# A change to a kernel

A Trainium2 kernel in raw Bass. Each change is traced through the code before it is run; then its result is given, and at the end why.

## The inputs

From the reference program:

~~~python
kernel_name = 'mk_cond_resid_d4_seqx_r2_0bb943'
~~~

The reference program's inputs, by name, type and shape:

~~~text
x: float32 [8, 512, 512]
fside_BxSxS_0: float32 [8, 512, 512]
itok_B_18_1004: int32 [8]
itok_B_0_5: int32 [8]
itok_B_0_8: int32 [8]
itok_B_0_3: int32 [8]
L0_cond_Wq: float32 [512, 512]
L0_cond_bq: float32 [512]
L0_cond_Wk: float32 [512, 512]
L0_cond_bk: float32 [512]
L0_cond_Wv: float32 [512, 512]
L0_cond_bv: float32 [512]
L0_cond_Wo: float32 [512, 512]
L0_cond_bo: float32 [512]
L0_cond_b_prev: float32 [1, 1, 512]
L0_cond_b_self: float32 [1, 1, 512]
L1_cond_braak_embed: float32 [6, 512]
L2_cond_W1: float32 [10, 512, 128]
L2_cond_b1: float32 [10, 128]
L2_cond_W2: float32 [10, 128, 512]
L2_cond_b2: float32 [10, 512]
L2_cond_gamma: float32 [10, 512]
L2_cond_beta: float32 [10, 512]
L3_cond_lora_A: float32 [4, 16, 512]
L3_cond_lora_B: float32 [4, 512, 16]
L3_cond_lang_embed: float32 [4, 512]
~~~

## The kernel

This version passes the check below. Parts that the changes do not touch are left out, as marked.

~~~python
from contextlib import ExitStack
import concourse.bass as bass
from concourse import mybir
F32 = mybir.dt.float32
F16 = mybir.dt.float16
I32 = mybir.dt.int32
ALU = mybir.AluOpType
ACT = mybir.ActivationFunctionType
AX_X = mybir.AxisListType.X
B, S, D = 8, 512, 512
H, DH = 16, 32
P = 128
NT = S // P
ND = D // P
NG, NJ = H // 4, 4
# ... lines 16 to 18 left out
EPS = 1e-5
# ... lines 20 to 25 left out
LOW_ROW = 32
NROWS = LOW_ROW + H
# ... lines 28 to 55 stand in the diff
        if maxima:
# ... lines 57 to 66 stand in the diff
        uses[bank].append(step)
    n = m = 0
    for step in order_mid(False, True):
        if step[0] == "MROW":
            give(2, step)
        elif step[0] in ("IN", "Q", "K", "KS", "VS", "V", "SROW"):
# ... lines 73 to 77 left out
    for g in range(NG):
        give(3, ("SELF", g))
    for g in range(NG):
# ... lines 81 to 83 left out
        for k in range(NT):
            give(4, ("ST", g, k, 0))
# ... lines 86 to 92 stand in the diff
        if step[0] in ring:
            give(ring[step[0]][step[1] % 2], step)
    for step in order_mid(True, False):
        if step[0] != "NORM":
            give(2, step)
# ... lines 98 to 103 stand in the diff
    with ctx:
        def sb(name, shape, dt=F32):
            return ctx.enter_context(nc.sbuf_tensor(name, shape, dt))
        def sem(name):
            return ctx.enter_context(nc.semaphore(name))
        ident = sb("ident", [P, P])
        w_hi = sb("w_hi", [P, 4, ND, D], F16)
        w_lo = sb("w_lo", [P, 4, ND, D], F16)
# ... lines 112 to 119 left out
        tiles_in = sb("tiles_in", [P, NT, D])
        xT = sb("xT", [P, 2, ND, S], F16)
        fT = sb("fT", [P, 2, ND, S], F16)
# ... lines 123 to 127 left out
        V = sb("V", [P, NT, D])
# ... lines 129 to 137 left out
        x1 = sb("x1", [P, NT, D])
# ... lines 139 to 147 left out
        st = sb("st", [P, 2, 8])
# ... lines 149 to 153 left out
        gr = sb("gr", [P, D])
        br = sb("br", [P, D])
# ... lines 156 to 172 left out
        mask16 = half[0:B, 0, 0, :]
        mask_dram = nc.dram_tensor("mask_rows", (B, S), F16, kind="Internal").ap()
        lone = {k: ctx.enter_context(nc.psum_tensor(f"bank{k}", [P, 512], F32)) for k in range(4)}
        pair = {k: ctx.enter_context(nc.psum_tensor(f"banks{k}", [P, 2, 512], F32)) for k in (4, 6)}
        full = {k: sem(f"full{k}") for k in USES}
        free = {k: sem(f"free{k}") for k in USES}
        def bank(step):
            k = WHERE[step][0]
# ... lines 181 to 193 stand in the diff
            return free[WHERE[step][0]]
        vec_in = sem("vec_in")
# ... lines 196 to 210 left out
        tile_in = [sem(f"tile_in{n}") for n in range(NT)]
        in_hi = sem("in_hi")
        qk_hi = sem("qk_hi")
        qk_lo = sem("qk_lo")
# ... lines 215 to 240 left out
        xb_done = sem("xb_done")
        xg_done = sem("xg_done")
        mean_done = sem("mean_done")
        sq_done = sem("sq_done")
        newton = sem("newton")
# ... lines 246 to 253 stand in the diff
                wait_full(eng, ("PV", g), i)
            else:
# ... lines 256 to 258 left out
        def hi_lo(eng, out_ap, left, right, close, fresh=True):
# ... lines 260 to 267 left out
        def _(eng):
# ... lines 269 to 272 left out
            eng.affine_select(out=ident[:, :], in_=ident[:, :], compare_op=ALU.not_equal, fill=1.0,
                              base=0, pattern=[[-1, P]], channel_multiplier=1).then_inc(sel_ready, 1)
            for n, low in enumerate((0, LOW_ROW)):
                for g in range(NG):
                    v = head_rows32[:, g, :].rearrange("h (j d) -> h j d", j=NJ)
                    eng.wait_ge(sel_ready, 1 + NG * n + g)
                    eng.affine_select(out=v, in_=v, compare_op=ALU.not_equal, fill=1.0 / RS, base=-g - low,
                                      pattern=[[-NG, NJ], [0, DH]], channel_multiplier=1).then_inc(sel_ready, 1)
            eng.wait_ge(sel_ready, 1 + 2 * NG)
            eng.iota(kpos, pattern=[[1, S]], base=0, channel_multiplier=0,
                     allow_small_or_imprecise_dtypes=True).then_inc(sel_ready, 1)
            def mid(tail, head, i):
                b = i + 1 if tail else i
# ... lines 286 to 292 stand in the diff
                    elif step[0] == "X2T":
                        t = step[1]
                        if t >= 2:
                            wait_read(eng, ("ADP", t - 2), i)
                        else:
                            wait_used(eng, NSTEP - 1, i)
                        if t == 0:
                            eng.wait_ge(par_in, i * 96 + 96)
# ... lines 301 to 316 stand in the diff
                    eng.tensor_tensor(x1[:, t, :], x1[:, t, :], bo_rows[:, :], ALU.add).then_inc(x_bo, 1)
            eng.wait_ge(vec_in, 6 * 16)
            mid(False, True, 0)
# ... lines 320 to 327 stand in the diff
        def _(eng):
            for n, (v, r) in enumerate(((bq, bq), (bk, bk), (bv, bv), (b_self, b_self), (b_prev, b_prev))):
                flat = v if len(v.shape) == 1 else v.rearrange("a c n -> (a c n)")
                eng.dma_start(vecs[4 * n:4 * n + 4, :], flat.rearrange("(t p) -> t p", p=P)).then_inc(vec_in, 16)
            eng.dma_start(bo_rows[:, :], bo.rearrange("(a n) -> a n", a=1).to_broadcast([P, D])).then_inc(vec_in, 16)
            eng.dma_start(idx[:, 0:B], stage_.rearrange("(a n) -> a n", a=1)).then_inc(idx_in, 16)
            eng.dma_start(idx[:, B:2 * B], lang_.rearrange("(a n) -> a n", a=1)).then_inc(idx_in, 16)
            eng.dma_start(idx[:, 2 * B:3 * B], rlang_.rearrange("(a n) -> a n", a=1)).then_inc(idx_in, 16)
# ... lines 336 to 345 left out
            def load_tile(n, b):
                src = x if n < NT else f
                t = n % NT
                if isinstance(b, int):
                    rows = src[b, t * P:(t + 1) * P, :]
                else:
                    rows = src[bass.ds(b, 1), t * P:(t + 1) * P, :].rearrange("a p n -> (a p) n")
                eng.dma_start(tiles_in[:, t, :], rows).then_inc(tile_in[t], 16)
            def whole(src, b):
                if isinstance(b, int):
                    return src[b].rearrange("(t p) n -> p t n", p=P)
                return src[bass.ds(b, 1), :, :].rearrange("a (t p) n -> p (a t) n", p=P)
# ... lines 358 to 369 stand in the diff
                            else:
                                eng.wait_ge(rows_ready, 5 + H)
# ... lines 372 to 378 stand in the diff
                                    eng.dma_start(KQ[r * DH:(r + 1) * DH, j, g, :, :],
                                                  half[j * DH:(j + 1) * DH, g % 2, parts, :]
                                                  ).then_inc(stacked[g], 16)
                    elif step[0] == "MROW":
# ... lines 383 to 385 left out
                    elif step[0] == "LORA":
                        t = step[1]
                        wait_read(eng, step, i)
                        if isinstance(i, int):
# ... lines 390 to 396 stand in the diff
                rlang = eng.value_load(idx[0:1, bass.ds(i + 2 * B, 1)], min_val=0, max_val=RLANGS - 1)
                wait_read(eng, ("MROW",), i)
                eng.dma_start(x1[:, :, :], whole(x, i)).then_inc(x_in, 16)
# ... lines 400 to 409 left out
                eng.dma_start(w2[:, :], W2[bass.ds(lang, 1), :, :].rearrange("a p n -> (a p) n")).then_inc(par_in, 16)
                eng.dma_start(b1c[:, :], b1[bass.ds(lang, 1), :].rearrange("a (p o) -> (a p) o", o=1)
# ... lines 412 to 458 stand in the diff
                                       scale=1.0 / WS if k else SCALE / WS).then_inc(read(step), 1)
                    elif kind == "VS":
                        wait_full(eng, step, b)
                        eng.activation(vsT[:, step[1], :], bank(step)[:, :], ACT.Copy, scale=1.0 / WS
                                       ).then_inc(read(step), 1)
                    elif kind == "V":
                        wait_full(eng, step, b)
                        eng.activation(V[:, step[1], :], bank(step)[:, :], ACT.Copy, scale=1.0 / WS
                                       ).then_inc(read(step), 1)
                    elif kind == "SMAX":
                        _, g, u = step
# ... lines 470 to 516 left out
            def attention(i):
                wait_read(eng, ("MROW",), i)
                for n in range(NSTEP):
# ... lines 520 to 522 left out
                    for u in range(2):
                        step = ("ST", g, k, u)
                        wait_full(eng, step, i)
                        eng.activation(big[:, n % 2, 2 * u:2 * u + 2, :], bank(step)[:, :, :], ACT.Exp
                                       ).then_inc(read(step), 1)
                    if k == 2 and g >= 1:
                        att_half(g - 1, i)
                wait_full(eng, ("PREPB",), i)
                eng.activation(lowB[0:RANK, :], lone[2][0:RANK, :], ACT.Copy).then_inc(read(("PREPB",)), 1)
# ... lines 532 to 542 stand in the diff
                    elif kind == "WO":
                        wait_read(eng, ("PREPA",), i)
                        wait_read(eng, step, i)
                        if t >= 2:
                            wait_full(eng, ("X1T", t - 2), i)
                        eng.activation(q1[:, t % 2, :], x1[:, t, :], ACT.Identity, bias=ecol[:, t:t + 1]
                                       ).then_inc(q1_done, 1)
                    elif kind == "S1":
                        eng.wait_ge(max1, i * NT + t + 1)
                        if t >= 2:
                            wait_full(eng, ("P1T", t - 2), i)
                        eng.activation(p1[:, t % 2, :], bank(step)[:, :], ACT.Exp, bias=nmax[:, t % 2:t % 2 + 1],
                                       accum_out=rsum[:, t % 2:t % 2 + 1]).then_inc(read(step), 1)
                    elif kind == "P1T":
                        wait_full(eng, step, i)
                        if t >= 2:
# ... lines 559 to 571 stand in the diff
            eng.memset(KQ[MASK_ROW:P, :, :, 1, :], BIG).then_inc(rows_ready, 1)
            eng.memset(KQ[MASK_ROW:P, :, :, 0, :], 1.0).then_inc(rows_ready, 1)
# ... lines 574 to 585 left out
            eng.tensor_scalar(mask16, kpos, lens_f[:, 0:1], -BIG, ALU.is_ge, ALU.mult).then_inc(mask_made, 1)
            for n in range(4):
                eng.wait_ge(w_hi_done, n + 1)
                eng.scalar_tensor_tensor(out=w_lo[:, n, :, :], in0=stage32[n % 2], scalar=WS, in1=w_hi[:, n, :, :],
                                         op0=ALU.mult, op1=ALU.subtract).then_inc(w_lo_done, 1)
                if n == 1:
                    eng.wait_ge(cols_full, 1)
                    eng.tensor_copy(cols[:, :], lone[0][:, 0:20]).then_inc(cols_done, 1)
                    eng.wait_ge(cols_done, 1)
                    eng.wait_ge(bias_full, 3)
                    eng.tensor_tensor(t2[:, 0:4], lone[1][:, 0:4], cols[:, 0:4], ALU.add).then_inc(cols_done, 1)
                    eng.tensor_tensor(bias_k[:, :], lone[1][:, 4:8], cols[:, 4:8], ALU.add).then_inc(bias_done, 1)
                    eng.tensor_tensor(t2[:, 4:8], lone[1][:, 8:12], cols[:, 4:8], ALU.add).then_inc(cols_done, 1)
                    eng.wait_ge(cols_done, 3)
                    eng.tensor_scalar(bias_q[:, :], t2[:, 0:4], SCALE, None, ALU.mult).then_inc(bias_done, 1)
# ... lines 601 to 617 stand in the diff
                        if g >= 2:
                            eng.wait_ge(stacked[g - 2], b * DMAS_PER_STACK + DMAS_PER_STACK)
                        elif tail:
                            eng.wait_ge(stacked[NG - 2 + g], i * DMAS_PER_STACK + DMAS_PER_STACK)
                        eng.tensor_copy(half[:, g % 2, 0 if k else 2, :], qk32[:, 2 if k else g % 2, :]
                                        ).then_inc(qk_hi, 1)
                    elif kind == "KS":
                        g = step[1]
                        wait_full(eng, step, b)
                        if g >= 1:
                            wait_full(eng, ("SELF", g - 1), b)
                        elif tail:
                            wait_full(eng, ("SELF", NG - 1), i)
                        eng.scalar_tensor_tensor(out=prod[:, :], in0=bank(step)[:, :], scalar=bias_ks[:, g:g + 1],
                                                 in1=qk32[:, g % 2, :], op0=ALU.add, op1=ALU.mult
                                                 ).then_inc(read(step), 1)
                    elif kind == "SMAX":
                        _, g, u = step
                        t, q = divmod(u, 2)
                        wait_full(eng, step, b)
                        eng.tensor_reduce(nmx[:, t, 2 * q * NG + g:2 * q * NG + g + NG + 1:NG],
                                          bank(step)[:, :, :], AX_X, ALU.max, negate=True).then_inc(max_done, 1)
                    elif kind == "MROW":
                        wait_full(eng, step, b)
# ... lines 642 to 647 stand in the diff
                        eng.tensor_tensor(self2[:, 1, :], shift[:, :], bank(step)[0:H, :], ALU.subtract
                                          ).then_inc(read(step), 1)
                        eng.tensor_tensor(self2[:, 0, :], shift[:, :], self2[:, 0, :], ALU.subtract
                                          ).then_inc(self_diff, 2)
                    elif kind == "SROW":
                        wait_full(eng, step, b)
                        eng.wait_ge(self_exp, b + 1)
                        eng.tensor_tensor(norms[:, 0, :], bank(step)[0:H, :], self2[:, 1, :], ALU.mult
                                          ).then_inc(read(step), 1)
                        wait_read(eng, step, b)
                        eng.tensor_tensor(norms[:, 0, :], norms[:, 0, :], self2[:, 0, :], ALU.add).then_inc(den, 1)
# ... lines 659 to 664 left out
                        eng.scalar_tensor_tensor(out=norms16[LOW_ROW:NROWS, :, :], in0=norms[:, :, :], scalar=RS,
                                                 in1=norms16[0:H, :, :], op0=ALU.mult, op1=ALU.subtract
                                                 ).then_inc(norms_lo, 1)
                    elif kind == "ADP":
                        t = step[1]
# ... lines 670 to 676 stand in the diff
                        wait_read(eng, step, i)
                        eng.tensor_scalar(st[:, t % 2, 1:2], st[:, t % 2, 0:1], -1.0 / D, None, ALU.mult
# ... lines 679 to 709 stand in the diff
                eng.tensor_copy(spread[:, g, :], lone[2][:, :]).then_inc(read(("NORMS", g)), 1)
                wait_full(eng, ("SELFW", g), i)
                wait_read(eng, ("VS", g), i)
                eng.tensor_tensor(vsT[:, g, :], lone[3][:, :], vsT[:, g, :], ALU.mult
                                  ).then_inc(read(("SELFW", g)), 1)
            def finish_group(g, i):
                wait_full(eng, ("PV", g), i)
                wait_read(eng, ("NORMS", g), i)
                eng.tensor_tensor(t1[:, :], bank(("PV", g))[:, :], spread[:, g, :], ALU.mult
                                  ).then_inc(read(("PV", g)), 1)
                wait_read(eng, ("PV", g), i)
                wait_read(eng, ("SELFW", g), i)
                eng.tensor_tensor(t2[:, :], t1[:, :], vsT[:, g, :], ALU.add).then_inc(att_f32, 1)
                eng.wait_ge(att_hi, i * NG + g + 1)
                eng.scalar_tensor_tensor(out=aT[:, 1, g, :], in0=t2[:, :], scalar=cols[:, 8 + g:9 + g],
                                         in1=aT[:, 0, g, :], op0=ALU.add, op1=ALU.subtract).then_inc(att_lo, 1)
            def attention(i):
                for g in range(NG):
# ... lines 728 to 737 stand in the diff
                                                 in1=x1[:, t, :], op0=ALU.mult, op1=ALU.add
                                                 ).then_inc(read(step), 1)
                    elif kind == "X1T":
                        eng.wait_ge(q1_hi, i * NT + t + 1)
                        eng.tensor_tensor(q1T[:, t % 2, 1, :, :], bank(step)[:, :].rearrange("p (t n) -> p t n", t=ND),
                                          q1T[:, t % 2, 0, :, :], ALU.subtract).then_inc(read(step), 1)
                    elif kind == "S1":
                        wait_full(eng, step, i)
                        if t >= 2:
                            wait_read(eng, ("S1", t - 2), i)
                        eng.tensor_reduce(nmax[:, t % 2:t % 2 + 1], bank(step)[:, :], AX_X, ALU.max,
                                          negate=True).then_inc(max1, 1)
                    elif kind == "P1T":
                        wait_read(eng, ("S1", t), i)
                        eng.reciprocal(rrec[:, t % 2:t % 2 + 1], rsum[:, t % 2:t % 2 + 1]).then_inc(rec1, 1)
                    elif kind == "PV1":
                        eng.wait_ge(rec1, i * NT + t + 1)
                        wait_full(eng, step, i)
                        eng.wait_ge(q1_done, i * NT + t + 1)
# ... lines 757 to 769 stand in the diff
            eng.wait_ge(sel_ready, 2 + 2 * NG)
            eng.wait_ge(vec_in, 96)
            eng.transpose(lone[0][:, 0:20], vecs[:, :], ident[0:20, 0:20]).then_inc(cols_full, 1)
# ... lines 773 to 784 left out
            def weights(w, d, n):
                at = slice(n * P, (n + 1) * P)
                return w_hi[:, w, d, at], w_lo[:, w, d, at]
            def transpose4(step, src, signal):
                for d in range(4):
                    mm = eng.transpose(bank(step)[:, d * P:(d + 1) * P], src[:, d * P:(d + 1) * P], ident[:, :])
                mm.then_inc(signal, 1)
            def mid(tail, head, i):
                b = i + 1 if tail else i
# ... lines 794 to 803 stand in the diff
                        src = xT if kind == "K" else fT
                        if kind == "Q" and g == 0:
                            wait_read(eng, ("IN", 2 * NT - 2), b)
                            wait_read(eng, ("IN", 2 * NT - 1), b)
                        wait_free(eng, step, b)
                        hi_lo(eng, bank(step)[:, :], [weights(w, d, g) for d in range(ND)],
                              [(src[:, 0, d, :], src[:, 1, d, :]) for d in range(ND)], True
                              ).then_inc(done(step), 1)
                    elif kind == "V":
                        t = step[1]
                        at = slice(t * P, (t + 1) * P)
                        wait_free(eng, step, b)
                        hi_lo(eng, bank(step)[:, :], [(xT[:, 0, d, at], xT[:, 1, d, at]) for d in range(ND)],
                              [(w_hi[:, 2, d, :], w_lo[:, 2, d, :]) for d in range(ND)], True
                              ).then_inc(done(step), 1)
# ... lines 819 to 825 left out
                    elif kind == "SMAX":
                        _, g, u = step
# ... lines 828 to 849 left out
                    elif kind == "X2T":
                        t = step[1]
                        wait_read(eng, ("PV1", t), i)
                        wait_free(eng, step, i)
                        transpose4(step, x1[:, t, :], done(step))
                    elif kind == "HID":
# ... lines 856 to 859 left out
                        for d in range(ND):
                            mm = eng.matmul(lone[2][:, 0:P], w1[:, d, :], x2T[:, t % 2, d * P:(d + 1) * P],
                                            start=(d == 0), stop=(d == ND - 1))
                        mm.then_inc(done(step), 1)
                    elif kind == "ADP":
                        wait_free(eng, step, i)
                        eng.matmul(lone[2][:, :], hT[:, step[1] % 2, :], w2[:, :], start=True, stop=True
                                   ).then_inc(done(step), 1)
                    elif kind == "X3T":
# ... lines 869 to 875 stand in the diff
                        for d in range(ND):
                            mm = eng.matmul(lone[2][0:RANK, 0:P], ecol[:, 4 + d * RANK:4 + (d + 1) * RANK],
                                            x3T[:, t % 2, d * P:(d + 1) * P], start=(d == 0), stop=(d == ND - 1))
                        mm.then_inc(done(step), 1)
                    elif kind == "LORA":
# ... lines 881 to 883 left out
                        eng.matmul(lone[2][:, :], lowT[:, step[1] % 2, :], lowB[:, :], start=True, stop=True
                                   ).then_inc(done(step), 1)
# ... lines 886 to 914 left out
            def small_tables(i):
# ... lines 916 to 920 left out
                mm.then_inc(done(("PREPB",)), 1)
# ... lines 922 to 925 left out
                mm.then_inc(done(("PREPA",)), 1)
            def attention(i):
                eng.wait_ge(shift_in, i * 16 + 16)
                scores(0, i)
                for n in range(NSTEP):
# ... lines 931 to 933 left out
                    if 2 <= n < 2 + NG:
# ... lines 935 to 944 stand in the diff
                        wait_free(eng, ("WO", t - t % 2), i)
                        hi_lo(eng, bank(("WO", t))[:, t % 2, :],
                              [(aT[:, 0, g, at], aT[:, 1, g, at]) for g in range(NG - 1)],
                              [(w_hi[:, 3, g, :], w_lo[:, 3, g, :]) for g in range(NG - 1)], False)
                    elif kind == "WO":
                        g, at = NG - 1, slice(t * P, (t + 1) * P)
                        if t == 0:
                            eng.wait_ge(att_lo, i * NG + NG)
                        hi_lo(eng, bank(step)[:, t % 2, :], [(aT[:, 0, g, at], aT[:, 1, g, at])],
                              [(w_hi[:, 3, g, :], w_lo[:, 3, g, :])], True, fresh=False).then_inc(done(step), 1)
                    elif kind == "X1T":
                        eng.wait_ge(q1_done, i * NT + t + 1)
                        wait_free(eng, step, i)
                        transpose4(step, q1[:, t % 2, :], done(step))
                    elif kind == "S1":
                        wait_read(eng, ("X1T", t), i)
                        wait_free(eng, step, i)
                        hi_lo(eng, bank(step)[:, :],
                              [(q1T[:, t % 2, 0, d, :], q1T[:, t % 2, 1, d, :]) for d in range(ND)],
                              [(fT[:, 0, d, :], fT[:, 1, d, :]) for d in range(ND)], True).then_inc(done(step), 1)
                    elif kind == "P1T":
                        wait_read(eng, ("S1", t), i)
                        wait_free(eng, step, i)
                        transpose4(step, p1[:, t % 2, :], done(step))
                    elif kind == "PV1":
                        if t == 0:
                            eng.wait_ge(f_in, i * 16 + 16)
                        wait_read(eng, ("P1T", t), i)
                        wait_free(eng, step, i)
                        for k in range(NT):
# ... lines 975 to 987 stand in the diff
        'L0_cond_bo', 'L0_cond_b_prev', 'L0_cond_b_self', 'L1_cond_braak_embed', 'L2_cond_W1', 'L2_cond_b1',
        'L2_cond_W2', 'L2_cond_b2', 'L2_cond_gamma', 'L2_cond_beta', 'L3_cond_lora_A', 'L3_cond_lora_B',
        'L3_cond_lang_embed']
_OUTS = [((B, S, D), 'float32')]
def kernel(**inputs):
# ... lines 993 to 998 left out
    for name in _INS:
        a = _np.ascontiguousarray(inputs[name])
        arrays[f"in_{name}_dram"] = a
        args.append(nc.dram_tensor(f"in_{name}_dram", a.shape, _mybir.dt.from_np(a.dtype), kind="ExternalInput").ap())
    for n, (shape, dtype) in enumerate(_OUTS):
        dt = _mybir.dt.from_np(_np.dtype(dtype))
        args.append(nc.dram_tensor(f"out_{n}_dram", shape, dt, kind="ExternalOutput").ap())
# ... lines 1006 to 1009 left out
~~~

## The check

Each version is built for the chip and then run in the instruction-level simulator with its race detector on. The run must end, and the outputs must be finite and agree with the reference within bounds. A version can fail by a data race, a semaphore race, a deadlock, NaN or inf, wrong values, a read of memory that it has not written, or a refusal by the build. The simulator fills memory that was never written with NaN and refuses most reads of bytes that still belong to an earlier tile.

## Change 1, to the kernel above

~~~diff
--- before.py
+++ after.py
@@ -28,28 +28,28 @@
 def order_mid(tail, head):
     adapters = []
     if tail:
-        for t in range(0, NT, 2):
-            adapters += [("X2T", t), ("HID", t), ("ADP", t), ("X2T", t + 1), ("HID", t + 1), ("ADP", t + 1),
-                         ("NORM", t), ("NORM", t + 1), ("X3T", t), ("LOW", t), ("LORA", t),
-                         ("X3T", t + 1), ("LOW", t + 1), ("LORA", t + 1)]
+        adapters = [("X2T", 0), ("HID", 0), ("ADP", 0), ("X2T", 1), ("HID", 1), ("ADP", 1), ("NORM", 0),
+                    ("X2T", 2), ("HID", 2), ("X2T", 3), ("HID", 3), ("X3T", 0), ("LOW", 0), ("ADP", 2),
+                    ("LORA", 0), ("X3T", 1), ("ADP", 3), ("NORM", 2), ("LOW", 1), ("LORA", 1),
+                    ("X3T", 2), ("LOW", 2), ("LORA", 2), ("X3T", 3), ("LOW", 3), ("LORA", 3)]
     if not head:
         return adapters
-    main = [("IN", n) for n in range(2 * NT)]
-    for g in range(0, NG, 2):
-        main += [("Q", g), ("K", g), ("Q", g + 1), ("K", g + 1), ("KS", g), ("VS", g), ("KS", g + 1), ("VS", g + 1)]
-    main += [("V", t) for t in range(NT - 1)]
+    main = [("IN", n) for n in range(NT, 2 * NT)]
+    for g in range(NG):
+        main += [("K", g), ("Q", g), ("KS", g)]
+    main += [("VS", g) for g in range(NG)] + [("V", t) for t in range(2)]
     maxima = [("SMAX", g, u) for g in range(NG) for u in range(2 * NT)]
-    opens = {g: main.index(("K", g)) + (4, 4, 5, 5)[g] for g in range(NG)}
+    opens = {g: main.index(("Q", g)) + OPEN[g] for g in range(NG)}
     out = []
     for i, step in enumerate(main):
         out.append(step)
         if step[0] == "VS":
             out.append(("SELF", step[1]))
-        if adapters and not (adapters[0][0] == "X3T" and i < 2 * NT + 1):
+        if adapters:
             out.append(adapters.pop(0))
             if adapters and adapters[0][0] == "NORM":
                 out.append(adapters.pop(0))
-        for _ in range(2):
+        for _ in range(MAXIMA_PER_STEP):
             if maxima and i >= opens[maxima[0][1]]:
                 out.append(maxima.pop(0))
     while maxima or adapters:
@@ -57,10 +57,13 @@
             out.append(maxima.pop(0))
         if adapters:
             out.append(adapters.pop(0))
-    return out + [("MROW",), ("V", NT - 1), ("SROW",)]
-ORDER_L1 = [("WOP", 0), ("WOP", 1), ("WO", 0), ("WOP", 2), ("WO", 1), ("WOP", 3), ("WO", 2), ("WO", 3),
-            ("X1T", 0), ("X1T", 1), ("S1", 0), ("X1T", 2), ("S1", 1), ("P1T", 0), ("X1T", 3), ("S1", 2),
-            ("PV1", 0), ("P1T", 1), ("S1", 3), ("PV1", 1), ("P1T", 2), ("PV1", 2), ("P1T", 3), ("PV1", 3)]
+    return out + [("MROW",), ("V", 2), ("V", 3), ("SROW",)]
+OPEN = (4, 4, 4, 4)
+MAXIMA_PER_STEP = 3
+ORDER_L1 = [("WOP", 0), ("WOP", 1), ("WO", 0), ("WOP", 2), ("WO", 1), ("WOP", 3), ("X1T", 0), ("WO", 2),
+            ("X1T", 1), ("WO", 3), ("S1", 0), ("X1T", 2), ("S1", 1), ("X1T", 3), ("P1T", 0), ("NIN", 0),
+            ("S1", 2), ("PV1", 0), ("P1T", 1), ("NIN", 1), ("S1", 3), ("PV1", 1), ("P1T", 2), ("NIN", 2),
+            ("PV1", 2), ("P1T", 3), ("NIN", 3), ("PV1", 3)]
 def plan_banks():
     uses = {k: [] for k in (0, 1, 2, 3, 4, 6)}
     def give(bank, step):
@@ -86,7 +89,7 @@
             give(6, ("ST", g, k, 1))
     give(2, ("PREPB",))
     give(3, ("PREPA",))
-    ring = {"X1T": (0, 1), "P1T": (1, 0), "S1": (2, 3), "PV1": (4, 6)}
+    ring = {"X1T": (0, 1), "P1T": (2, 3), "S1": (2, 3), "PV1": (4, 6), "NIN": (0, 1)}
     for t in range(NT):
         give((4, 6)[t // 2], ("WO", t))
     for step in ORDER_L1:
@@ -98,6 +101,7 @@
     where = {step: (k, c) for k, steps in uses.items() for c, step in enumerate(steps)}
     return where, {k: len(steps) for k, steps in uses.items()}
 WHERE, USES = plan_banks()
+BEFORE = {k: NT // 2 if k < 2 else 0 for k in USES}
 def build_program(nc, x, f, len_, stage_, lang_, rlang_, Wq, bq, Wk, bk, Wv, bv, Wo, bo, b_prev, b_self,
                   embed, W1, b1, W2, b2, gamma, beta, lora_A, lora_B, lang_embed, out):
     ctx = ExitStack()
@@ -181,13 +185,13 @@
             return lone[k] if k < 4 else pair[k]
         def wait_free(eng, step, b):
             k, c = WHERE[step]
-            eng.wait_ge(free[k], b * USES[k] + c)
+            eng.wait_ge(free[k], b * USES[k] + (BEFORE[k] + c))
         def wait_full(eng, step, b):
             k, c = WHERE[step]
-            eng.wait_ge(full[k], b * USES[k] + c + 1)
+            eng.wait_ge(full[k], b * USES[k] + (BEFORE[k] + c + 1))
         def wait_read(eng, step, b):
             k, c = WHERE[step]
-            eng.wait_ge(free[k], b * USES[k] + c + 1)
+            eng.wait_ge(free[k], b * USES[k] + (BEFORE[k] + c + 1))
         def done(step):
             return full[WHERE[step][0]]
         def read(step):
@@ -246,8 +250,8 @@
         normed = sem("normed")
         scaled = sem("scaled")
         x3_done = sem("x3_done")
-        stored = [sem("stored0"), sem("stored1")]
-        NEWTON = 12
+        stored = sem("stored")
+        NEWTON = 15
         def wait_used(eng, n, i):
             g, k = divmod(n, NT)
             if k == NT - 1:
@@ -286,7 +290,7 @@
                 for step in order_mid(tail, head):
                     if step[0] in ("Q", "K"):
                         g, k = step[1], int(step[0] == "K")
-                        eng.wait_ge(qk_hi, b * 2 * NG + 2 * g + k + 1)
+                        eng.wait_ge(qk_hi, b * 2 * NG + 2 * g + 2 - k)
                         hi = 0 if k else 2
                         eng.tensor_tensor(half[:, g % 2, hi + 1, :], qk32[:, 2 if k else g % 2, :],
                                           half[:, g % 2, hi, :], ALU.subtract).then_inc(qk_lo, 1)
@@ -301,16 +305,18 @@
                         wait_read(eng, ("PV1", t), i)
                         eng.tensor_tensor(xb[:, t % 2, :], x1[:, t, :], b2r[:, :], ALU.add).then_inc(xb_done, 1)
                     elif step[0] == "NORM":
-                        t = step[1]
-                        wait_full(eng, ("X2T", t), i)
-                        eng.wait_ge(xb_done, i * NT + t + 1)
-                        eng.tensor_tensor(x1[:, t, :], x1[:, t, :], br[:, :], ALU.add).then_inc(xg_done, 1)
-                        eng.wait_ge(normed, i * NT + t + 1)
-                        eng.tensor_tensor(y[:, t % 2, :], y[:, t % 2, :], gr[:, :], ALU.mult).then_inc(scaled, 1)
-                        eng.wait_ge(scaled, i * NT + t + 1)
-                        eng.wait_ge(xg_done, i * NT + t + 1)
-                        eng.tensor_tensor(y[:, t % 2, :], y[:, t % 2, :], x1[:, t, :],
-                                          ALU.add).then_inc(x3_done, 1)
+                        for t in (step[1], step[1] + 1):
+                            wait_full(eng, ("X2T", t), i)
+                            eng.wait_ge(xb_done, i * NT + t + 1)
+                            eng.tensor_tensor(x1[:, t, :], x1[:, t, :], br[:, :], ALU.add).then_inc(xg_done, 1)
+                        for t in (step[1], step[1] + 1):
+                            eng.wait_ge(normed, i * NT + t + 1)
+                            eng.tensor_tensor(y[:, t % 2, :], y[:, t % 2, :], gr[:, :], ALU.mult
+                                              ).then_inc(scaled, 1)
+                            eng.wait_ge(scaled, i * NT + t + 1)
+                            eng.wait_ge(xg_done, i * NT + t + 1)
+                            eng.tensor_tensor(x1[:, t, :], y[:, t % 2, :], x1[:, t, :], ALU.add
+                                              ).then_inc(x3_done, 1)
             def add_bo(i):
                 eng.wait_ge(x_in, i * 16 + 16)
                 for t in range(NT):
@@ -320,8 +326,6 @@
             with eng.Fori(0, B - 1) as i:
                 add_bo(i)
                 mid(True, True, i)
-                for n in range(2):
-                    eng.wait_ge(stored[n], i * (NT // 2 * 16) + NT // 2 * 16)
             add_bo(B - 1)
             mid(True, False, B - 1)
         @block.sync
@@ -358,12 +362,9 @@
             def mid(tail, head, i):
                 b = i + 1 if tail else i
                 for step in order_mid(tail, head):
-                    if step[0] == "IN" and step[1] < NT:
-                        wait_full(eng, step, b)
-                        load_tile(step[1] + NT, b)
-                    elif step[0] in ("Q", "K"):
+                    if step[0] in ("Q", "K"):
                         g, k = step[1], int(step[0] == "K")
-                        if g == 0 and k == 0:
+                        if g == 0 and k:
                             row = mask_dram[bass.ds(b, 1), :] if tail else mask_dram[b:b + 1, :]
                             if tail:
                                 wait_full(eng, ("ST", NG - 1, NT - 1, 1), i)
@@ -372,7 +373,7 @@
                             eng.dma_start(KQ[MASK_ROW:MASK_ROW + 1, :, :, 0, :].rearrange("o j g n -> o (j g) n"),
                                           row.to_broadcast([H, S]).rearrange("(o h) n -> o h n", o=1)
                                           ).then_inc(mask_in, 16)
-                        if k:
+                        if not k:
                             eng.wait_ge(qk_lo, b * 2 * NG + 2 * g + 2)
                             for r, parts in enumerate((slice(0, 3, 2), slice(1, 3), slice(0, 4, 3))):
                                 for j in range(NJ):
@@ -390,7 +391,7 @@
                             dst = out[i, t * P:(t + 1) * P, :]
                         else:
                             dst = out[bass.ds(i, 1), t * P:(t + 1) * P, :].rearrange("a p n -> (a p) n")
-                        eng.dma_start(dst, y[:, t % 2, :]).then_inc(stored[t % 2], 16)
+                        eng.dma_start(dst, x1[:, t, :]).then_inc(stored, 16)
             def params(i):
                 stage = eng.value_load(idx[0:1, bass.ds(i, 1)], min_val=0, max_val=STAGES - 1)
                 lang = eng.value_load(idx[0:1, bass.ds(i + B, 1)], min_val=0, max_val=LANGS - 1)
@@ -412,47 +413,55 @@
                               ).then_inc(par_in, 16)
                 for dst, src in ((b2r, b2), (gr, gamma), (br, beta)):
                     eng.dma_start(dst[:, :], src[bass.ds(lang, 1), :].to_broadcast([P, D])).then_inc(par_in, 16)
+            def swap_tiles(i):
+                for n in range(NT):
+                    wait_full(eng, ("NIN", n), i)
+                    load_tile(n + NT, i + 1)
             def prefetch(i):
                 for t in range(NT):
                     wait_full(eng, ("IN", NT + t), i)
                     load_tile(t, i + 1)
             for t in range(NT):
                 load_tile(t, 0)
+            swap_tiles(-1)
             mid(False, True, 0)
             with eng.Fori(0, B - 1) as i:
                 params(i)
                 prefetch(i)
+                swap_tiles(i)
                 mid(True, True, i)
             params(B - 1)
             mid(True, False, B - 1)
-            for n in range(2):
-                eng.wait_ge(stored[n], B * NT // 2 * 16)
+            eng.wait_ge(stored, B * NT * 16)
         @block.scalar
         def _(eng):
             for n in range(4):
                 eng.wait_ge(w_in[n % 2], 16 * (n // 2 + 1))
                 eng.activation(w_hi[:, n, :, :], stage32[n % 2], ACT.Copy, scale=WS).then_inc(w_hi_done, 1)
             eng.wait_ge(bias_done, 3)
+            def take_high(step, b, big_t):
+                n = step[1] % NT
+                wait_full(eng, step, b)
+                eng.activation(big_t[:, 0, :, n * P:(n + 1) * P], bank(step)[:, :].rearrange("p (t n) -> p t n", t=ND),
+                               ACT.Copy).then_inc(in_hi, 1)
             def mid(tail, head, i):
                 b = i + 1 if tail else i
                 for step in order_mid(tail, head):
                     kind = step[0]
                     if kind == "IN":
-                        n = step[1]
-                        dst = (xT if n < NT else fT)[:, 0, :, (n % NT) * P:(n % NT + 1) * P]
-                        wait_full(eng, step, b)
-                        eng.activation(dst, bank(step)[:, :].rearrange("p (t n) -> p t n", t=ND), ACT.Copy
-                                       ).then_inc(in_hi, 1)
+                        take_high(step, b, fT)
                     elif kind in ("Q", "K"):
                         g, k = step[1], int(kind == "K")
                         wait_full(eng, step, b)
-                        if k:
-                            eng.wait_ge(qk_lo, b * 2 * NG + 2 * g)
-                        elif g >= 2:
-                            eng.wait_ge(qk_lo, b * 2 * NG + 2 * g - 3)
+                        if k and g >= 1:
+                            eng.wait_ge(qk_lo, b * 2 * NG + 2 * g - 1)
+                        elif k and tail:
+                            eng.wait_ge(qk_lo, b * 2 * NG - 1)
+                        elif not k and g >= 2:
+                            eng.wait_ge(qk_lo, b * 2 * NG + 2 * g - 2)
                             wait_read(eng, ("KS", g - 2), b)
-                        elif tail:
-                            eng.wait_ge(qk_lo, i * 2 * NG + 2 * NG - 3 + 2 * g)
+                        elif not k and tail:
+                            eng.wait_ge(qk_lo, i * 2 * NG + 2 * NG - 2 + 2 * g)
                             wait_read(eng, ("KS", NG - 2 + g), i)
                         eng.activation(qk32[:, 2 if k else g % 2, :], bank(step)[:, :], ACT.Identity,
                                        bias=(bias_k if k else bias_q)[:, g:g + 1],
@@ -532,11 +541,13 @@
                 wait_full(eng, ("PREPA",), i)
                 eng.activation(ecol[:, :], lone[3][:, 0:4 + 4 * RANK], ACT.Copy).then_inc(read(("PREPA",)), 1)
                 att_half(NG - 1, i)
-            def layer1(i):
+            def layer1(i, head):
                 for step in ORDER_L1:
                     kind = step[0]
                     t = step[-1]
-                    if kind == "X1T":
+                    if kind == "NIN" and head:
+                        take_high(step, i, xT)
+                    elif kind == "X1T":
                         wait_full(eng, step, i)
                         eng.activation(q1T[:, t % 2, 0, :, :], bank(step)[:, :].rearrange("p (t n) -> p t n", t=ND),
                                        ACT.Copy).then_inc(q1_hi, 1)
@@ -559,13 +570,15 @@
                             wait_full(eng, ("PV1", t - 2), i)
                         eng.activation(p1T[:, t % 2, :, :], bank(step)[:, :].rearrange("p (t n) -> p t n", t=NT),
                                        ACT.Copy).then_inc(read(step), 1)
+            for n in range(NT):
+                take_high(("NIN", n), -1, xT)
             mid(False, True, 0)
             with eng.Fori(0, B - 1) as i:
                 attention(i)
-                layer1(i)
+                layer1(i, True)
                 mid(True, True, i)
             attention(B - 1)
-            layer1(B - 1)
+            layer1(B - 1, False)
             mid(True, False, B - 1)
         @block.vector
         def _(eng):
@@ -601,17 +614,18 @@
                     eng.tensor_scalar(bias_ks[:, :], t2[:, 4:8], WS, None, ALU.mult).then_inc(bias_done, 1)
             eng.wait_ge(bias_done, 3)
             eng.wait_ge(mask_out, 16)
+            def take_low(step, b, big_t, high_count):
+                n = step[1] % NT
+                at = slice(n * P, (n + 1) * P)
+                eng.wait_ge(in_hi, high_count)
+                eng.tensor_tensor(big_t[:, 1, :, at], bank(step)[:, :].rearrange("p (t n) -> p t n", t=ND),
+                                  big_t[:, 0, :, at], ALU.subtract).then_inc(read(step), 1)
             def mid(tail, head, i):
                 b = i + 1 if tail else i
                 for step in order_mid(tail, head):
                     kind = step[0]
                     if kind == "IN":
-                        n = step[1]
-                        big_t = xT if n < NT else fT
-                        at = slice((n % NT) * P, (n % NT + 1) * P)
-                        eng.wait_ge(in_hi, b * 2 * NT + n + 1)
-                        eng.tensor_tensor(big_t[:, 1, :, at], bank(step)[:, :].rearrange("p (t n) -> p t n", t=ND),
-                                          big_t[:, 0, :, at], ALU.subtract).then_inc(read(step), 1)
+                        take_low(step, b, fT, b * 2 * NT + step[1] + 1)
                     elif kind in ("Q", "K"):
                         g, k = step[1], int(kind == "K")
                         wait_read(eng, step, b)
@@ -642,6 +656,7 @@
                         wait_read(eng, ("SELF", NG - 1), b)
                         if tail:
                             eng.wait_ge(shift_in, b * 16)
+                            eng.wait_ge(stored, b * NT * 16)
                         eng.tensor_tensor(shift[:, :], bank(step)[0:H, :], self2[:, 0, :], ALU.min
                                           ).then_inc(self_neg, 1)
                         eng.wait_ge(self_neg, b + 1)
@@ -670,7 +685,7 @@
                         wait_full(eng, step, i)
                         eng.wait_ge(xb_done, i * NT + t + 1)
                         if t >= 2:
-                            eng.wait_ge(stored[t % 2], i * NT // 2 * 16 + (t // 2) * 16)
+                            eng.wait_ge(x3_done, i * NT + t - 1)
                         eng.scalar_tensor_tensor(out=y[:, t % 2, :], in0=lone[2][:, :], scalar=1.0,
                                                  in1=xb[:, t % 2, :], op0=ALU.mult, op1=ALU.add,
                                                  accum_out=st[:, t % 2, 0:1]).then_inc(read(step), 1)
@@ -679,31 +694,32 @@
                                           ).then_inc(mean_done, 1)
                     elif kind == "NORM":
                         t = step[1]
-                        s_ = st[:, t % 2, :]
-                        si = s_.bitcast(I32)
-                        var, r, c = s_[:, 3:4], s_[:, 4:5], s_[:, 5:6]
-                        base = i * (NT * NEWTON) + t * NEWTON
-                        eng.wait_ge(sq_done, i * NT + t + 1)
-                        eng.tensor_scalar(var, s_[:, 2:3], 1.0 / D, EPS, ALU.mult, ALU.add).then_inc(newton, 1)
+                        si = st[:, :, :].bitcast(I32)
+                        var, r, c, c_int, r_int = (st[:, :, 3], st[:, :, 4], st[:, :, 5], si[:, :, 5], si[:, :, 4])
+                        base = i * (NT // 2 * NEWTON) + t // 2 * NEWTON
+                        eng.wait_ge(sq_done, i * NT + t + 2)
+                        eng.tensor_scalar(var, st[:, :, 2], 1.0 / D, EPS, ALU.mult, ALU.add).then_inc(newton, 1)
                         eng.wait_ge(newton, base + 1)
-                        eng.tensor_scalar(si[:, 5:6], si[:, 3:4], 1, None, ALU.logical_shift_right).then_inc(newton, 1)
+                        eng.tensor_scalar(c_int, si[:, :, 3], 1, None, ALU.logical_shift_right).then_inc(newton, 1)
                         eng.wait_ge(newton, base + 2)
-                        eng.tensor_scalar(si[:, 4:5], si[:, 5:6], -1, 0x5F3759DF, ALU.mult, ALU.add).then_inc(newton, 1)
+                        eng.tensor_scalar(r_int, c_int, -1, 0x5F3759DF, ALU.mult, ALU.add).then_inc(newton, 1)
                         for n in range(3):
-                            eng.wait_ge(newton, base + 3 + 3 * n)
-                            eng.scalar_tensor_tensor(out=c, in0=r, scalar=r, in1=var, op0=ALU.mult,
-                                                     op1=ALU.mult).then_inc(newton, 1)
-                            eng.wait_ge(newton, base + 4 + 3 * n)
+                            eng.wait_ge(newton, base + 3 + 4 * n)
+                            eng.tensor_tensor(c, r, r, ALU.mult).then_inc(newton, 1)
+                            eng.wait_ge(newton, base + 4 + 4 * n)
+                            eng.tensor_tensor(c, c, var, ALU.mult).then_inc(newton, 1)
+                            eng.wait_ge(newton, base + 5 + 4 * n)
                             eng.tensor_scalar(c, c, -0.5, 1.5, ALU.mult, ALU.add).then_inc(newton, 1)
-                            eng.wait_ge(newton, base + 5 + 3 * n)
+                            eng.wait_ge(newton, base + 6 + 4 * n)
                             eng.tensor_tensor(r, r, c, ALU.mult).then_inc(newton, 1)
                         eng.wait_ge(newton, base + NEWTON)
-                        eng.tensor_scalar(y[:, t % 2, :], y[:, t % 2, :], s_[:, 1:2], r, ALU.add, ALU.mult
-                                          ).then_inc(normed, 1)
+                        for n in range(2):
+                            eng.tensor_scalar(y[:, n, :], y[:, n, :], st[:, n, 1:2], st[:, n, 4:5], ALU.add, ALU.mult
+                                              ).then_inc(normed, 1)
                     elif kind == "LORA":
                         t = step[1]
                         wait_full(eng, step, i)
-                        eng.tensor_tensor(y[:, t % 2, :], lone[2][:, :], y[:, t % 2, :], ALU.add
+                        eng.tensor_tensor(x1[:, t, :], lone[2][:, :], x1[:, t, :], ALU.add
                                           ).then_inc(read(step), 1)
             def take_norms(g, i):
                 wait_full(eng, ("NORMS", g), i)
@@ -728,10 +744,12 @@
                     take_norms(g, i)
                 for g in range(NG):
                     finish_group(g, i)
-            def layer1(i):
+            def layer1(i, head):
                 for step in ORDER_L1:
                     kind, t = step[0], step[-1]
-                    if kind == "WO":
+                    if kind == "NIN" and head:
+                        take_low(step, i, xT, i * 2 * NT + (2 * NT + t + 1))
+                    elif kind == "WO":
                         eng.wait_ge(x_bo, i * NT + t + 1)
                         wait_full(eng, step, i)
                         eng.scalar_tensor_tensor(out=x1[:, t, :], in0=bank(step)[:, t % 2, :], scalar=1.0 / WS,
@@ -757,13 +775,15 @@
                         eng.scalar_tensor_tensor(out=x1[:, t, :], in0=bank(step)[:, 0, :],
                                                  scalar=rrec[:, t % 2:t % 2 + 1], in1=x1[:, t, :],
                                                  op0=ALU.mult, op1=ALU.add).then_inc(read(step), 1)
+            for n in range(NT):
+                take_low(("NIN", n), -1, xT, n + 1)
             mid(False, True, 0)
             with eng.Fori(0, B - 1) as i:
                 attention(i)
-                layer1(i)
+                layer1(i, True)
                 mid(True, True, i)
             attention(B - 1)
-            layer1(B - 1)
+            layer1(B - 1, False)
             mid(True, False, B - 1)
         @block.tensor
         def _(eng):
@@ -794,10 +814,10 @@
                 for step in order_mid(tail, head):
                     kind = step[0]
                     if kind == "IN":
-                        n = step[1]
-                        eng.wait_ge(tile_in[n % NT], b * 32 + (16 if n < NT else 32))
+                        n = step[1] - NT
+                        eng.wait_ge(tile_in[n], b * 32 + 32)
                         wait_free(eng, step, b)
-                        transpose4(step, tiles_in[:, n % NT, :], done(step))
+                        transpose4(step, tiles_in[:, n, :], done(step))
                     elif kind in ("Q", "K", "KS", "VS"):
                         g = step[1]
                         w = {"Q": 0, "K": 1, "KS": 1, "VS": 2}[kind]
@@ -869,7 +889,7 @@
                         t = step[1]
                         eng.wait_ge(x3_done, i * NT + t + 1)
                         wait_free(eng, step, i)
-                        transpose4(step, y[:, t % 2, :], done(step))
+                        transpose4(step, x1[:, t, :], done(step))
                     elif kind == "LOW":
                         t = step[1]
                         wait_free(eng, step, i)
@@ -935,10 +955,17 @@
                         spread_norms(n - 2, i)
                     if n == NSTEP - 3:
                         small_tables(i)
-            def layer1(i):
+            def next_x(step, i):
+                n = step[1]
+                eng.wait_ge(tile_in[n], i * 32 + 48)
+                wait_free(eng, step, i)
+                transpose4(step, tiles_in[:, n, :], done(step))
+            def layer1(i, head):
                 for step in ORDER_L1:
                     kind, t = step[0], step[-1]
-                    if kind == "WOP":
+                    if kind == "NIN" and head:
+                        next_x(step, i)
+                    elif kind == "WOP":
                         at = slice(t * P, (t + 1) * P)
                         if t == 0:
                             eng.wait_ge(att_lo, i * NG + NG - 1)
@@ -975,13 +1002,15 @@
                             mm = eng.matmul(bank(step)[:, 0, :], p1T[:, t % 2, k, :], f_keep[:, k, :],
                                             start=(k == 0), stop=(k == NT - 1))
                         mm.then_inc(done(step), 1)
+            for n in range(NT):
+                next_x(("NIN", n), -1)
             mid(False, True, 0)
             with eng.Fori(0, B - 1) as i:
                 attention(i)
-                layer1(i)
+                layer1(i, True)
                 mid(True, True, i)
             attention(B - 1)
-            layer1(B - 1)
+            layer1(B - 1, False)
             mid(True, False, B - 1)
 _INS = ['x', 'fside_BxSxS_0', 'itok_B_18_1004', 'itok_B_0_5', 'itok_B_0_8', 'itok_B_0_3',
         'L0_cond_Wq', 'L0_cond_bq', 'L0_cond_Wk', 'L0_cond_bk', 'L0_cond_Wv', 'L0_cond_bv', 'L0_cond_Wo',
~~~

### Trace

1. Inventory of the diff, in order.
- `order_mid`: new adapter interleave. `main` drops the x tiles (`IN` is 4..7), runs K, Q, KS per g, then all VS, V0, V1. New `OPEN` and `MAXIMA_PER_STEP = 3`; V2, V3 follow MROW.
- `ORDER_L1`: adds `NIN` 0..3 (x tiles of the next batch) and moves X1T earlier.
- Rings: P1T on banks 2/3, NIN on banks 0/1. `BEFORE` is 2 for banks 0 and 1, and is added in the three wait helpers.
- `stored` is one semaphore; `NEWTON = 15`.
- gpsimd: `qk_hi` count, paired NORM, result written into x1, the loop's `stored` waits removed.
- sync: no f load at IN, K/Q roles swapped, store from x1, new `swap_tiles`.
- scalar: `take_high`, new `qk_lo` counts, NIN in `layer1` and in a prologue.
- vector: `take_low`, `stored` wait in MROW, `x3_done` wait in ADP, paired Newton, LORA into x1.
- tensor: `next_x`, IN without x tiles, X3T from x1, prologue.

2. Do the bank counts start right? On banks 0 and 1 the ring steps are X1T then NIN, and the tail gives only bank 2. So NIN n sits at c = USES-2 or USES-1. With b = -1, `wait_free` gives -U+2+U-2 = 0, then 1; `wait_full` gives 1, then 2. A bank's first use in batch 0 waits for `free` >= 2. The offsets agree.

3. Does `in_hi` match? The prologue gives 1..4. IN 4..7 in batch 0 give 5..8. NIN t in `layer1(i)` waits i*8+8+t+1, then batch i+1 IN 4 waits (i+1)*8+5. The counts run without a gap.

4. Does `tile_in` match? x of batch 0 brings 16; `swap_tiles(-1)` loads f after NIN is full, bringing 32. IN waits b*32+32. `prefetch(i)` brings i*32+48, which `next_x` waits for. `swap_tiles(i)` then brings (i+1)*32+32. Each reload waits for the transpose that read the tile.

5. Is xT free when NIN writes it? By that name, its readers on TensorE are K, V and VS matmuls of batch i, issued before the NIN transposes. The Trainium skill's TensorE page says matmuls complete in program order, and `take_high` waits for NIN full, so those readers have finished.

6. The K/Q swap: the `qk_lo` order is K0=1, Q0=2, K1=3, Q1=4. Scalar K g waits 2g-1, the low part of K g-1. Q g waits 2g-2, the low part of Q g-2, and also KS g-2. In the tail, Q g waits i*8+6+2g, the count of Q 2+g. The gpsimd wait `2 * g + 2 - k` gives 1 for K0 and 2 for Q0. The sync stack now fires at Q with 2g+2. These agree.

7. Who reads `prod`, and when? Vector at KS writes the single buffer `prod[:, :]`, after:
`if g >= 1: wait_full(eng, ("SELF", g - 1), b)`.
This line is unchanged. The SELF step is emitted only by
`if step[0] == "VS": out.append(("SELF", step[1]))`.
In the old `main`, KS 0, VS 0 (with SELF 0) came before KS 1, so SELF 0 stood ahead of the waiter.

8. New `main` by index: IN 0-3; K0 4, Q0 5, KS0 6; K1 7, Q1 8, KS1 9; K2 10, Q2 11, KS2 12; K3 13, Q3 14, KS3 15; VS0 16 with SELF 0 after it. So KS 1 comes at index 9 and SELF 0 after index 16. In `mid(False, True, 0)`, vector reaches KS 1 and waits for `full` of SELF 0's bank, which is bank 3 by `give(3, ("SELF", g))`.

9. Can TensorE run ahead to SELF 0 while vector stands still? opens[0] = 5+4 = 9, so three SMAX steps follow index 9, and three more follow each later index. More than twenty SMAX steps are listed before VS0. Vector alone releases them: `eng.tensor_reduce(nmx...)` with `bank(step)[:, :, :]` and its max row. Their operand is a two-bank tile, of which only `pair[4]` and `pair[6]` exist. At most two can be filled before vector must release one, and vector is held at KS 1.

10. A second block appears independently. KS 1's own bank is released only by vector's `scalar_tensor_tensor` after the wait. Vector's high copies for K2, which feed gpsimd and sync, also lie behind it. The exact ring for K, Q and KS is in left-out lines, but only four lone banks exist and seven `main` steps separate KS 1 from VS 0.

11. Could something else raise `full[3]` to the count? The tensor lines for SELF are left out, but the step list fixes where SELF stands, and the other printed bank 3 uses (SELFW, PREPA, S1, P1T, X1-stage work) come in or after attention. Those lie behind this mid on TensorE's queue. The tile, K and Q signals do not stand for SELF. The cycle is: vector KS 1 -> SELF 0 full -> TensorE past the SMAX steps -> vector release. It is closed.

12. Remaining places. Adapters: ADP 0 precedes HID 2 and ADP 1 precedes HID 3, so hT's two slots survive; ADP 2 waits `x3_done` i*4+1, the reader of y[0]. Newton: 3 + 3*4 = 15 increments per pair, equal to `NEWTON`, and `sq_done` t+2 covers both tiles. x1 as store source: vector's MROW waits `stored` >= b*64 before its release, and the x1 reload waits for MROW read. Final `stored` is 8*4*16 = 512. No second fault shows here.

13. Weighing: banks, tiles, K/Q counts and x1 reuse all close. The order of KS 1 against SELF 0 is inverted on every schedule, in the first mid of batch 0, before any output is stored. The forecast is that vector stands at KS 1 and TensorE at an early SMAX or a full lone bank, with the others behind them.

Verdict before the run: it deadlocks (chance of passing: 3 in 100).

### Result

The version deadlocked.

~~~text
DeadlockException: Deadlock detected!
simulate(): machine quiescent with 60 timeline(s) still parked — deadlock:
  core 0 I-103: parked on SemWait { wait: SyncWait { sync_type: semaphore, id: 134, ant_name: Some("qk_hi"), wait_mode: sem_ge_imm, wait_value: Some(5), wait_reg: None }, receive_overhead_ns: 35 }
  core 0 I-1792: parked on SemWait { wait: SyncWait { sync_type: semaphore, id: 103, ant_name: Some("full3"), wait_mode: sem_ge_imm, wait_value: Some(1), wait_reg: None }, receive_overhead_ns: 7 }
  core 0 I-2907: parked on SemWait { wait: SyncWait { sync_type: semaphore, id: 110, ant_name: Some("free4"), wait_mode: sem_ge_imm, wait_value: Some(1), wait_reg: None }, receive_overhead_ns: 29 }
[cut]
~~~

## Trying a fix

Step 8 found it: I-1792 holds vector at KS 1 on `full3` 1, the SELF 0 count. I-103, `qk_hi` 5, is gpsimd at K 2; I-2907, `free4` 1, is likely TensorE at a third SMAX. SELF g must precede KS g + 1, so it belongs after KS g.

~~~diff
--- before.py
+++ after.py
@@ -44,5 +44,5 @@
     for i, step in enumerate(main):
         out.append(step)
-        if step[0] == "VS":
+        if step[0] == "KS":
             out.append(("SELF", step[1]))
         if adapters:
~~~

SELF g now stands directly after KS g, whose vector step writes `prod`, and before KS g + 1, which overwrites it. The printed waits then point only at earlier steps, and the SELF order on bank 3 stays the same. The risk is a left-out SELF line that relies on VS, or a second fault in the K/Q swap, the paired Newton or the x1 reuse. The printed counts agree, so passing is likely. Chance of passing: 80 in 100.

The patched version passed the check.

The run confirms that listing SELF g after KS g clears the deadlock and that nothing else in change 1 fails the check; the version was not run on a chip. The patch cures the fault and drops no wait. TensorE now meets SELF g right behind KS g; what it waits for there stands in left-out lines, so for those lines only the passing run speaks. After K g + 1, with SELF 3 later, is another place by the printed order.

## Why change 1 failed

The rule comes from the code: vector's KS g waits for SELF g - 1, so a step list shared by all engines has to name SELF g - 1 before KS g, unless TensorE can reach SELF g - 1 without a release that comes only after vector's KS g. Here TensorE could not: the SMAX steps between them need banks to be released. Before the change, `main` put VS g, and SELF with it, ahead of KS g + 1. A chip would hang too: the Trainium skill's page on debugging hangs names unsatisfiable semaphore waits as a cause.

The trace in hindsight. Steps 7 to 9 decided it, by setting KS 1 at index 9 against SELF 0 after index 16.

Step 5, "K, V and VS matmuls": VS does not stand among the readers of xT, since `src = xT if kind == "K" else fT` gives it fT. By that name, the printed matmul readers of xT are K and V, and the step's conclusion stands.

Step 9, "More than twenty SMAX steps": 19 precede VS 0 (8 + 8 + 3). In the same step, "three more follow each later index": only two follow index 11 and two follow index 14, because of `opens`. "Vector alone releases them" is not what the code shows: vector's `tensor_reduce` raises `max_done`, not `read(step)`. The release of an SMAX bank stands in left-out lines, and scalar has an SMAX branch there. That this release hangs on vector, as steps 9 and 11 take it, is therefore inferred; the message shows only that `free4` had not reached 1.

Step 10, "seven `main` steps separate KS 1 from VS 0": six stand between them. "A second block appears independently": KS 1's bank and K 2's high copy are held by the same wait, and the patched version passes with that one order mended.

Step 11, "X1-stage work" on bank 3: `X1T` is on banks 0 and 1.

Step 10 left the ring for K, Q and KS open. The wait on `free4` >= 1 fits a queue that stops at the third SMAX, the second use of bank 4.

To carry over. When a hand-written step order shared by several engines is regrouped, list the position of each step that a wait names, including steps appended by a rule such as SELF after VS, and check that it precedes the waiter or that the producing engine can reach it without the waiter's releases.
